# A change to a kernel

A Trainium2 kernel in raw Bass. Each change is traced through the code before it is run; then its result is given, and at the end why.

## The inputs

From the reference program:

~~~python
kernel_name = 'mk_gps_d1_gnn_r8_2e20fa'
~~~

The reference program's inputs, by name, type and shape:

~~~text
x: float32 [12500, 256]
src: int32 [212500]
dst: int32 [212500]
edge_weight: float32 [212500]
L0_gnn_W1: float32 [256, 256]
L0_gnn_b1: float32 [256]
L0_gnn_W2: float32 [256, 256]
L0_gnn_b2: float32 [256]
L0_gnn_eps: float32 [1]
L0_mix_w_qkv: float32 [768, 256, 5]
L0_mix_bn_gamma: float32 [768]
L0_mix_bn_beta: float32 [768]
L0_mix_w_dw: float32 [768, 1, 5]
L0_mix_w_pw: float32 [768, 32, 1]
L0_mix_w_res: float32 [256, 512, 1]
L0_mix_b_res: float32 [256]
L0_ffn_attention_mask: float32 [8, 1, 1, 512]
L0_ffn_wr: float32 [256, 1]
L0_ffn_br: float32 [1]
L0_ffn_w1: float32 [256, 1024]
L0_ffn_b1: float32 [1024]
L0_ffn_w2: float32 [1024, 256]
L0_ffn_b2: float32 [256]
~~~

## The kernel

This version passes the check below. Parts that the changes do not touch are left out, as marked.

~~~python
from contextlib import ExitStack
import numpy as np
import concourse.bass as bass
from concourse import mybir
ALU = mybir.AluOpType
ACT = mybir.ActivationFunctionType
F32 = mybir.dt.float32
I32 = mybir.dt.int32
BF16 = mybir.dt.bfloat16
AX_X = mybir.AxisListType.X
P = 128
D = 256
C = 2
QC = 6
HID = 1024
HC = HID // P
RING = 18
SEL_RING = 12
LEAD = 8
WINDOWS = 4
G = 7
LN_EPS = 1e-5
TINY = 1e-18
BALL = float(np.float32(1.0 - 1e-5))
AMAX = float(np.arctanh(np.float64(np.float32(1.0 - 1e-5))))
ATT_EPS = 1e-15
BIG = 1.0e6
LOWEST = -3.0e38
class Link:
    def __init__(self, eng, sem, per, i):
        self.eng, self.sem, self.per, self.n, self.i = eng, sem, per, 0, i
    def __call__(self, ins):
        self.n += 1
        ins.then_inc(self.sem, 1)
        self.eng.wait_ge(self.sem, self.i * self.per + self.n)
    def close(self):
        assert self.n == self.per, (self.n, self.per)
def build(nc, a, out):
    x, dst, edges = a["x"], a["dst"], a["edges"]
    N, E = x.shape[0], a["n_edges"]
    NT = -(-N // P)
    NS = NT // 2
    LAST = N - (NT - 1) * P
    ET = -(-E // P)
    EC = -(-ET // P)
    SLOTS = -(-E // (NT * P)) + 1
    STEP_SLOTS = 2 * SLOTS
    TURNS = STEP_SLOTS // RING
    WIN = SLOTS * P
    TOP = N // 2 - 1
    assert NT % (2 * G) == 0 and STEP_SLOTS % RING == 0 and STEP_SLOTS % SEL_RING == 0
    with ExitStack() as ctx:
        def sb(name, shape, dt=F32):
            return ctx.enter_context(nc.sbuf_tensor(name, shape, dt))
        def psum(name, shape, dt=F32):
            return ctx.enter_context(nc.psum_tensor(name, shape, dt))
        def sem(name):
            return ctx.enter_context(nc.semaphore(name))
        def dram(name, shape, dt=F32):
            return nc.dram_tensor(name, shape, dt, kind="Internal").ap()
# ... lines 61 to 68 left out
        msg = [rings[:, D * q:D * (q + 1)] for q in range(RING)]
        sel = [rings[:, RING * D + P * q:RING * D + P * (q + 1)] for q in range(SEL_RING)]
        rem_msg = sb("rem_msg", [P, D])
        rem_sel = sb("rem_sel", [P, P])
# ... lines 73 to 88 left out
        b1_col, br_col, eps_col, eps1_col = cols[:, 0:2], cols[:, 2:3], cols[:, 3:4], cols[:, 4:5]
# ... lines 90 to 94 left out
        def view(base, at, *shape):
            n = 1
            for s in shape:
                n *= s
            v = base[:, at:at + n]
            if len(shape) == 2:
                v = v.rearrange("p (a b) -> p a b", b=shape[1])
            if len(shape) == 3:
                v = v.rearrange("p (a b c) -> p a b c", b=shape[1], c=shape[2])
            return v
# ... lines 105 to 112 left out
        banks = [psum(f"bank{b}", [P, 512]) for b in range(5)]
        qkv = psum("qkv", [P, 3, 2, 2, P])
        agg = banks[3:5]
# ... lines 116 to 158 left out
            def load(dst_ap, src_ap):
                act.dma_start(dst_ap, src_ap).then_inc(params_landed, 16)
# ... lines 161 to 181 left out
        def tables_pool(pool):
            g = nc.gpsimd
            g.iota(iota[:, :], [[1, P]], base=0, channel_multiplier=0,
                   allow_small_or_imprecise_dtypes=True).then_inc(consts_ready, 1)
            g.iota(iota_m, [[1, EC * P]], base=0, channel_multiplier=0,
                   allow_small_or_imprecise_dtypes=True).then_inc(consts_ready, 1)
            g.iota(thr, [[0, 1]], base=0, channel_multiplier=P,
                   allow_small_or_imprecise_dtypes=True).then_inc(consts_ready, 1)
            g.memset(zeros, 0.0).then_inc(consts_ready, 1)
            g.memset(ones, 1.0).then_inc(consts_ready, 1)
# ... lines 192 to 195 left out
        N_CONST = 7
        def counted(eng, s, reg, by=1):
            eng.wait_ge(s, eng.snap(reg, min_val=1, max_val=1 << 20))
            eng.reg_add(reg, reg, by)
        def tables_vector(dve):
            v = nc.vector
            v.memset(att_eps_col, ATT_EPS)
            v.memset(tiny_col, TINY)
        def tables_ends(dve):
            v = nc.vector
            dve.wait_ge(rows_landed, 16)
            v.tensor_copy(rows, rows.bitcast(I32)).then_inc(rows_float, 1)
            dve.wait_ge(rows_float, 1)
            v.tensor_reduce(ends[:, 0, :], rows, AX_X, ALU.max)
            v.tensor_reduce(ends[:, 1, :], rows, AX_X, ALU.min).then_inc(ends_ready, 1)
            for k in range(2):
                dve.wait_ge(ends_turned, k + 1)
                v.tensor_copy(endsT[:EC, k, :], banks[k][0:EC, 0:P]).then_inc(ends_out, 1)
        def tables_chunks(dve):
            v = nc.vector
# ... lines 216 to 252 left out
        def tables_tensor(pe):
            pe.wait_ge(h0T_ready, 4 * G)
            pe.wait_ge(ends_ready, 1)
            for k in range(2):
                nc.tensor.transpose(banks[k][0:EC, 0:P], ends[:, k, :], ident[:, :]).then_inc(ends_turned, 1)
        LN_EXP_SET, GELU_SET = 6, 11
        def load_act_set(act, number):
            act.add_instruction(mybir.InstLoadActFuncSet(name=nc.get_next_instruction_name(), act_func_set_id=number,
                                                         engine=mybir.EngineType.Activation, ins=[], outs=[]))
# ... lines 262 to 272 left out
        NG = NT // G
# ... lines 274 to 277 left out
        NORM_LINKS = 9
        var_ready, rsqrt_seed = sem("var_ready"), sem("rsqrt_seed")
        act_norm_link = sem("act_norm_link")
        def norm_cols(h):
            pair = [view(st[h], 56 + 16 * q, 2, 8)[:, :, 0:G] for q in range(3)]
            return pair + [st[h][:, 104 + 8 * q:104 + 8 * q + G] for q in range(4)]
        def newton(v, link, y, x_, t):
            link(v.tensor_tensor(t, y, y, ALU.mult))
            link(v.scalar_tensor_tensor(t, t, -0.5, x_, ALU.mult, ALU.mult))
            link(v.scalar_tensor_tensor(y, t, 1.5, y, ALU.add, ALU.mult))
        def node_rows(t, first, n):
            if isinstance(first, int):
                r = t[first * P:(first + n) * P, :]
            else:
                r = t[bass.ds(first * P, n * P), :]
            return r.rearrange("(t p) d -> p t d", p=P)
        def norm_sync(sp):
            def load(g, h):
                sp.dma_start(xb[h], node_rows(x, g * G, G)).then_inc(x_landed[h], 16)
            def store(g, h):
                sp.dma_start(node_rows(xn_dram, g * G, G), xnb[h]).then_inc(xn_stored[h], 16)
# ... lines 299 to 373 left out
        def norm_scalar(act):
# ... lines 375 to 377 left out
            def rsqrt_table(g, h):
                var, y, t = norm_cols(h)[:3]
                link = Link(act, act_norm_link, 1, g)
                act.wait_ge(var_ready, g + 1)
                link(nc.scalar.activation(t, var, ACT.Ln))
                nc.scalar.activation(y, t, ACT.Exp, scale=-0.5).then_inc(rsqrt_seed, 1)
                link.close()
            def log(g, h):
                num, den, ln, s0 = norm_cols(h)[3:]
                act.wait_ge(ln_in, g + 1)
                nc.scalar.activation(ln, num, ACT.Ln).then_inc(ln_out, 1)
            def scale(g, h, k):
                s0 = norm_cols(h)[6]
                if k == 0:
                    act.wait_ge(s0_ready, g + 1)
                    if not (isinstance(g, int) and g < 2):
                        act.wait_ge(gram_used, g * G - G)
                nc.scalar.activation(hb[h][:, k], xnb[h][:, k], ACT.Copy, scale=s0[:, k:k + 1]).then_inc(h0_ready, 1)
            def copy(g, k):
                counted(act, h0_turned, turned)
                for c in range(C):
                    ins = nc.scalar.activation(h0T[:, c, bass.ds((g * G + k) * P, P)],
                                               turn_bank[k][:, c * P:(c + 1) * P],
                                               ACT.Copy, accum_out=h0_sums[:, c, bass.ds(g * G + k, 1)])
                ins.then_inc(h0T_ready, 1)
            def step(g, h):
                rsqrt_table(g + 1, 1 - h)
                for k in range(G):
                    copy(g, k)
                    if k == 2:
                        log(g + 1, 1 - h)
                    if k >= G - 3:
                        for m in range(2 * (k - (G - 3)), 2 * (k - (G - 3)) + 2):
                            scale(g + 1, 1 - h, m)
                scale(g + 1, 1 - h, G - 1)
# ... lines 413 to 422 left out
        def norm_tensor(pe):
            pe.wait_ge(consts_ready, N_CONST)
            for b in range(4):
                nc.tensor.matmul(gram[:, b * P:(b + 1) * P], zeros, zeros, start=(b == 0), stop=False,
                                 skip_group_check=True)
            def step(g, h, first):
                for k in range(G):
                    pe.wait_ge(h0_ready, g * G + (k + 1))
# ... lines 431 to 436 left out
                    for c in range(C):
                        ins = nc.tensor.matmul(gram[:, c * D:(c + 1) * D], hb[h][:, k, c * P:(c + 1) * P], hb[h][:, k],
                                               start=False, stop=False, skip_group_check=True)
                    ins.then_inc(gram_used, 1)
            step(0, 0, True)
            for g in range(1, 4):
                step(g, g % 2, False)
            tables_tensor(pe)
            pe.wait_ge(ends_out, 2)
            with pe.Fori(2, NG // 2) as u:
                step(u * 2, 0, False)
                step(u * 2 + 1, 1, False)
            nc.tensor.matmul(gram[:, 0:P], zeros, zeros, start=False, stop=True,
                             skip_group_check=True).then_inc(gram_done, 1)
        gsb = view(work, 0, C, D)
        gw = view(work, 512, C, QC * P)
# ... lines 453 to 457 left out
        def bn_scalar(act):
            link = Link(act, act_bn_link, 1, 0)
            act.wait_ge(bn_var_ready, 1)
            link(nc.scalar.activation(bn_t[:, 40:46], bn_t[:, 16:22], ACT.Ln))
            nc.scalar.activation(bn_y, bn_t[:, 40:46], ACT.Exp, scale=-0.5).then_inc(bn_seed, 1)
        act_bn_link = sem("act_bn_link")
        gw_banks = [[banks[0][:, :], banks[1][:, 0:D]], [banks[2][:, :], banks[3][:, 0:D]]]
        def bn_vector(dve):
            v = nc.vector
# ... lines 467 to 478 left out
            for q in range(QC):
                v.tensor_scalar(mixW[:, q, :], mixW[:, q, :], wdw[:, q:q + 1], None, ALU.mult)
            v.tensor_scalar(eps1_col, eps_col, 1.0, None, ALU.add)
            dve.wait_ge(gw_done, 1)
            for c in range(C):
# ... lines 484 to 486 left out
            dve.wait_ge(stat_done, 1)
            link(v.tensor_copy(hm, banks[4][:, 8:8 + QC]))
            link(v.tensor_tensor(t1, hm, hm, ALU.mult))
            link(v.tensor_tensor(t1, banks[4][:, 0:QC], t1, ALU.subtract))
            link(v.tensor_scalar(t1, t1, 0.0, LN_EPS, ALU.max, ALU.add))
            v.tensor_copy(t1, t1).then_inc(bn_var_ready, 1)
# ... lines 493 to 498 left out
        def bn_tensor(pe):
# ... lines 500 to 509 left out
            for q in range(QC):
                for c in range(C):
                    nc.tensor.matmul(banks[4][:, q:q + 1], gw[:, c, q * P:(q + 1) * P], ones[:, 0:1],
                                     start=(c == 0), stop=(c == C - 1))
                for c in range(C):
                    ins = nc.tensor.matmul(banks[4][:, 8 + q:9 + q], wqkvT[:, c, q * P:(q + 1) * P],
                                           bn_t[:, c:c + 1], start=(c == 0), stop=(c == C - 1))
            ins.then_inc(stat_done, 1)
        xin_both = view(work, 0, 2, D)
        xnin_both = view(work, 512, 2, D)
        xin = [xin_both[:, h] for h in range(2)]
        xnin = [xnin_both[:, h] for h in range(2)]
        h2T = view(work, 1024, QC, 2 * P)
        rk = view(work, 2560, 512)
# ... lines 524 to 526 left out
        outT = view(work, 4608, 4, P)
        ft = [view(work, 5120 + D * h, D) for h in range(2)]
        sup = [view(work, 5632 + D * h, D) for h in range(2)]
        supT = view(work, 6144, C, 2 * P)
        gT = view(work, 6144, C, 2 * P)
        u_row = view(work, 6656, D)
        x2_both = view(work, 6912, 2, D)
        x2b = [x2_both[:, h] for h in range(2)]
        rq = view(work, 7936, 512)
        x3T = view(work, 8560, C, 2 * P)
        hT = view(work, 9072, HC, 2 * P)
        sq_dump = view(work, 9072, QC * P).bitcast(BF16)
        sq_om = view(work, 9840, D).bitcast(BF16)
        sq_ft = [view(work, at_, P).bitcast(BF16) for at_ in (10096, 6144)]
        mix_s = [view(work, 8448 + 32 * h, 32) for h in range(2)]
        nsq = [m[:, 0:1] for m in mix_s]
        n3sq = [m[:, 2:3] for m in mix_s]
        s_col = [m[:, 4:5] for m in mix_s]
        c_col = [m[:, 5:6] for m in mix_s]
        s_y = [m[:, 6:7] for m in mix_s]
        s_t = [m[:, 8:9] for m in mix_s]
        n3_y = [m[:, 10:11] for m in mix_s]
        n3_t = [m[:, 11:12] for m in mix_s]
        pair_s = view(work, 8512, 48)
        n4sq, n4_y, n4_t, n4, e4, f4 = (pair_s[:, 2 * q:2 * q + 2] for q in range(6))
        tail_mv = view(pair_s, 16, 2, 2)
        tail_var, tail_y, tail_t, tail_acc = (pair_s[:, 20 + 2 * q:22 + 2 * q] for q in range(4))
        f_col = [f4[:, h:h + 1] for h in range(2)]
        tail_stats = [pair_s[:, 32 + 6 * h:38 + 6 * h] for h in range(2)]
        sumk = [m[:, 16:32] for m in mix_s]
        slot_used = sem("slot_used")
        msg_landed = [sem(f"msg_landed{q}") for q in range(RING)]
        sel_ready = sem("sel_ready")
        window_landed = [sem(f"window_landed{b}") for b in range(WINDOWS)]
        dst_ready = sem("dst_ready")
        rem_used, rem_edges_landed, rem_dst_ready, rem_ready, rem_landed = (
            sem("rem_used"), sem("rem_edges_landed"), sem("rem_dst_ready"), sem("rem_ready"), sem("rem_landed"))
        h1_done, h2_ready, s2_done, nsq_ready, s_ready = (
            sem("h1_done"), sem("h2_ready"), sem("s2_done"), sem("nsq_ready"), sem("s_ready"))
        vs_ready, v_read, om_ready, n3_ready = sem("vs_ready"), sem("v_read"), sem("om_ready"), sem("n3_ready")
        om_turned, outT_ready, ft_done, ft_read = (
            sem("om_turned"), sem("outT_ready"), sem("ft_done"), sem("ft_read"))
        n4_ready, n4c_ready, th_ready = sem("n4_ready"), sem("n4c_ready"), sem("th_ready")
        s_seed, var2_ready, var2_seed = sem("s_seed"), sem("var2_ready"), sem("var2_seed")
        act_mix_link, act_tail_link = sem("act_mix_link"), sem("act_tail_link")
        sup_ready, sup_turned, supT_ready = sem("sup_ready"), sem("sup_turned"), sem("supT_ready")
        w1_done, g1_ready, w2_done, w2_read = sem("w1_done"), sem("g1_ready"), sem("w2_done"), sem("w2_read")
        out_ready = sem("out_ready")
        xin_landed, xnin_landed = sem("xin_landed"), sem("xnin_landed")
        base_stored = sem("base_stored")
        x3_turned, x3T_ready, hid_done, hid_read = sem("x3_turned"), sem("x3T_ready"), sem("hid_done"), sem("hid_read")
        y_done, y_read = sem("y_done"), sem("y_read")
        mix_link, tail_link = sem("mix_link"), sem("tail_link")
        SUP_BANK, X3_BANK, W1_BANK, W2_BANK = banks[1], banks[2], banks[1], banks[2]
        H1_BANK, OUT_BANK, FT_BANK = (banks[0], banks[1], banks[0]), (banks[1], banks[2]), (banks[2], banks[1])
        HID_BANK, Y_BANK = [qkv_flat[:, q % 3] for q in range(4)], banks[0]
        PE_AT = dict(sup=0, x3=0, qkv=(0, 10), w1=1, h1=(12, 17, 20), w2=4, outT=(13, 23), ft=(16, 27), hid=(23, 23,
                     27, 29), y=(31, 32, 32, 35))
        DVE_AT = dict(scale=(5, 10), out=(6, 13), c=(12, 18), ft=(14, 29), sup=(27, 0), n4=1, f=4, y=5, x=3,
                      combine=(6, 12), rstd=16, tail_out=(20, 24), stage=(0, 27))
        FFN_AT, m_next = {}, 0
        for i in range(2, NS):
            if i % 9 != 8:
                FFN_AT[i], m_next = m_next, m_next + 1
        LATE = list(range(m_next, NS))
        ran = lambda i: sum(k <= i for k in FFN_AT)
        def x3_rows(m, h):
            return h0T[:, h, 2 * m * P:2 * (m + 1) * P]
        def after(eng, s, v):
            if not (isinstance(v, int) and v <= 0):
                eng.wait_ge(s, v)
        def row_range(t, first, n):
            return t[bass.ds(first, n), :] if not isinstance(first, int) else t[first:first + n, :]
        def both_rows(t, i):
            return t[2 * i * P:2 * (i + 1) * P].rearrange("(t p) d -> p t d", p=P)
        def load_xn(eng, i):
            after(eng, sup_ready, 2 * i)
            eng.dma_start(xnin_both, both_rows(xn_dram, i)).then_inc(xnin_landed, 16)
        def load_x(eng, j):
            after(eng, w2_read, 2 * j)
            if j < NS - 1:
                eng.dma_start(xin_both, both_rows(x, j)).then_inc(xin_landed, 16)
            else:
                eng.dma_start(xin_both[:, 0], x[(NT - 2) * P:(NT - 1) * P]).then_inc(xin_landed, 16)
                eng.dma_start(xin_both[:LAST, 1], x[(NT - 1) * P:N]).then_inc(xin_landed, 16)
        def store_rows(eng, j):
            eng.wait_ge(out_ready, 2 * j + 2)
            if j < NS - 1:
                eng.dma_start(both_rows(out, j), x2_both).then_inc(base_stored, 16)
            else:
                eng.dma_start(out[(NT - 2) * P:(NT - 1) * P], x2_both[:, 0]).then_inc(base_stored, 16)
                eng.dma_start(out[(NT - 1) * P:N], x2_both[:LAST, 1]).then_inc(base_stored, 16)
        def load_window(eng, t):
            first = eng.value_load(bounds[0:1, 2 * t:2 * t + 1], min_val=0, max_val=ET * P)
            after(eng, slot_used, RING + (t - WINDOWS + 1) * SLOTS)
            eng.dma_start(window[t % WINDOWS][:, :, :].rearrange("p k c -> p (k c)"),
                          edges[bass.ds(first * 3, 3 * WIN)].rearrange("(p n) -> p n", p=P)
                          ).then_inc(window_landed[t % WINDOWS], 16)
        def main_sync(sp):
            sp.wait_ge(bounds_landed, 16)
            for t in range(4):
                load_window(sp, t)
            sp.wait_ge(bn_ready, 1)
            load_xn(sp, 0)
# ... lines 631 to 639 left out
        def main_pool(pool):
# ... lines 641 to 647 left out
            def rem_chunk(t):
# ... lines 649 to 654 left out
                pool.reg_add(rem_in, rem_in, 16)
                nc.gpsimd.indirect_dma_start(out=rem_msg[:, :], out_offset=None, in_=xn_dram[:, :],
                                             in_offset=bass.IndirectOffsetOnAxis(ap=rem_edges[:, 0:1], axis=0)
                                             ).then_inc(rem_landed, 16)
                nc.gpsimd.tensor_scalar(rem_dst[:, :], rem_edges[:, 1:2], float(-P * t), None, ALU.add
                                        ).then_inc(rem_dst_ready, 1)
                counted(pool, rem_dst_ready, rem_turn)
                nc.gpsimd.tensor_scalar(rem_sel[:, :], iota[:, :], rem_dst[:, :], rem_edges[:, 2:3].bitcast(F32),
                                        ALU.is_equal, ALU.mult).then_inc(rem_ready, 1)
            rem_turn = pool.alloc_register("rem_turn_p")
            pool.reg_mov(rem_turn, 1)
            for t in range(NT):
                pool.wait_ge(window_landed[t % WINDOWS], 16 * (t // WINDOWS + 1))
                for k in range(SLOTS):
                    q = (t * SLOTS + k) % RING
                    pool.wait_ge(slot_used, t * SLOTS + k + 1)
                    nc.gpsimd.indirect_dma_start(
                        out=msg[q][:, :], out_offset=None, in_=xn_dram[:, :],
                        in_offset=bass.IndirectOffsetOnAxis(ap=window[t % WINDOWS][:, k, 0:1], axis=0)
                    ).then_inc(msg_landed[q], 16)
# ... lines 675 to 681 left out
        def main_scalar(act):
            s = nc.scalar
            def mix_norms(i, h):
                act.wait_ge(s2_done, i * 2 + (h + 1))
                s.activation(sq_dump, qkv.rearrange("p r i s c -> p (r i s c)"),
                             ACT.Square, accum_out=nsq[h]).then_inc(nsq_ready, 1)
            def mix_s_seed(i, h, link):
                act.wait_ge(nsq_ready, i * 2 + (h + 1))
                link(s.activation(s_t[h], nsq[h], ACT.Ln, bias=tiny_col))
                s.activation(s_y[h], s_t[h], ACT.Exp, scale=-0.5).then_inc(s_seed, 1)
            def mix_v(i, h, link):
                act.wait_ge(s_ready, i * 2 + (h + 1))
                after(act, om_ready, i * 2 + h)
                q_in, k_in, v_in = (qkv[:, role].rearrange("p i s c -> p (i s c)") for role in range(3))
                link(s.activation(om, v_in, ACT.Square, scale=s_col[h], bias=att_eps_col))
                link(s.activation(om, om, ACT.Ln))
                s.activation(om, om, ACT.Exp, scale=-1.0)
                s.activation(vs, v_in, ACT.Identity, scale=s_col[h], bias=att_eps_col).then_inc(vs_ready, 1)
                s.activation(v_raw, v_in, ACT.Copy)
                s.activation(rk, k_in, ACT.Relu)
                s.activation(rq, q_in, ACT.Relu).then_inc(v_read, 1)
            def mix_n3(i, h, link):
                act.wait_ge(om_ready, i * 2 + (h + 1))
                link(s.activation(sq_om, om, ACT.Square, accum_out=n3sq[h]))
                link(s.activation(n3_t[h], n3sq[h], ACT.Ln, bias=tiny_col))
                s.activation(n3_y[h], n3_t[h], ACT.Exp, scale=-0.5).then_inc(n3_ready, 1)
            def mix_outT(i, h):
                act.wait_ge(om_turned, i * 2 + (h + 1))
                after(act, ft_done, i * 2 + h)
                s.activation(outT.rearrange("p c n -> p (c n)"), OUT_BANK[h][:, :], ACT.Copy
                             ).then_inc(outT_ready, 1)
            def mix_n4(i, h):
                act.wait_ge(ft_read, i * 2 + (h + 1))
                return s.activation(sq_ft[h], ft[h], ACT.Square, accum_out=n4sq[:, h:h + 1])
            def mix_n4_seed(i, link):
                after(act, w2_done, i)
                link(mix_n4(i, 1))
                link(s.activation(n4_t, n4sq, ACT.Ln, bias=tiny_col))
                s.activation(n4_y, n4_t, ACT.Exp, scale=-0.5).then_inc(n4_ready, 1)
            def mix_exp(i):
                act.wait_ge(n4c_ready, i + 1)
                s.activation(e4, n4, ACT.Exp, scale=-2.0).then_inc(th_ready, 1)
            def tail_var_seed(j, link):
                act.wait_ge(var2_ready, j + 1)
                link(s.activation(tail_t, tail_var, ACT.Ln))
                s.activation(tail_y, tail_t, ACT.Exp, scale=-0.5).then_inc(var2_seed, 1)
            def tail_supT(j):
                act.wait_ge(sup_turned, j + 1)
                after(act, w2_done, j)
                s.activation(supT.rearrange("p c n -> p (c n)"), SUP_BANK[:, :], ACT.Copy).then_inc(supT_ready, 1)
            def tail_g1(j):
                act.wait_ge(w1_done, j + 1)
                for c in range(C):
                    ins = s.activation(gT[:, c], W1_BANK[:, c * D:(c + 1) * D], ACT.Relu, bias=b1_col[:, c:c + 1])
                ins.then_inc(g1_ready, 1)
            def ffn_x3T(m):
                act.wait_ge(x3_turned, m + 1)
                after(act, hid_done, 4 * m)
                s.activation(x3T.rearrange("p c n -> p (c n)"), X3_BANK[:, :], ACT.Copy).then_inc(x3T_ready, 1)
            def ffn_gelu(m, q):
                act.wait_ge(hid_done, 4 * m + (q + 1))
                after(act, y_done, m)
                for e in range(2):
                    k = 2 * q + e
                    ins = s.activation(hT[:, k], HID_BANK[q][:, e * D:(e + 1) * D], ACT.Gelu_apprx_tanh,
                                       bias=fb1[:, k:k + 1])
                ins.then_inc(hid_read, 1)
            def ffn(m):
                for q in range(4):
                    ffn_gelu(m, q)
            def mix_h2(i, q):
                after(act, s2_done, i * 2)
                act.wait_ge(h1_done, i * 3 + (q + 1))
                for e in range(2):
                    k = 2 * q + e
                    ins = s.activation(h2T[:, k], H1_BANK[q][:, e * D:(e + 1) * D], ACT.Relu,
                                       scale=bn_a[:, k:k + 1], bias=bn_b[:, k:k + 1])
                ins.then_inc(h2_ready, 1)
            def step(i, j, m):
                mix = Link(act, act_mix_link, 10, i)
                tail = Link(act, act_tail_link, 3, j)
                last = i == NS - 1
                if j >= 0:
                    mix_n4_seed(j, tail)
# ... lines 766 to 778 left out
                mix_v(i, 1, mix)
                if not last:
                    mix_h2(i + 1, 0)
                if j >= 0:
                    tail_var_seed(j, tail)
                    tail.close()
                mix_n4(i, 0)
                if not last:
                    mix_h2(i + 1, 1)
                    mix_h2(i + 1, 2)
# ... lines 789 to 818 left out
        MIX_LINKS, TAIL_LINKS = 24, 19
        def y_rows(m):
            return h0T[:, :, 2 * m * P:2 * (m + 1) * P]
        def ffn_result(m):
            nc.vector.wait_ge(y_done, m + 1)
            nc.vector.tensor_tensor(y_rows(m), Y_BANK[:, :].rearrange("p (t d) -> p t d", d=D),
                                    fb2_row[:, :].unsqueeze(1).broadcast_to([P, 2, D]), ALU.add).then_inc(y_read, 1)
        def main_vector(dve):
            v = nc.vector
            def start_tile(t):
                b = t % WINDOWS
                after(dve, slot_used, RING + (t - WINDOWS + 1) * SLOTS)
                dve.wait_ge(window_landed[b], 16 * (t // WINDOWS + 1))
                v.tensor_scalar(window_dst[b][:, :], window[b][:, :, 1], float(-P * t), None, ALU.add
                                ).then_inc(dst_ready, 1)
            def edge(i, k):
                t = 2 * i + k // SLOTS
                b = t % WINDOWS
                after(dve, slot_used, RING - SEL_RING + i * STEP_SLOTS + k + 1)
                if k % SLOTS == 0:
                    dve.wait_ge(dst_ready, t + 1)
                v.tensor_scalar(sel[k % SEL_RING], iota[:, :], window_dst[b][:, k % SLOTS:k % SLOTS + 1],
                                window[b][:, k % SLOTS, 2:3].bitcast(F32), ALU.is_equal, ALU.mult
                                ).then_inc(sel_ready, 1)
            def mix_scale(i, h, link):
                dve.wait_ge(s_seed, i * 2 + (h + 1))
                newton(v, link, s_y[h], nsq[h], s_t[h])
                v.tensor_scalar(s_col[h], s_y[h], AMAX, 1.0, ALU.mult, ALU.min).then_inc(s_ready, 1)
            def mix_recip(i, h, link):
                dve.wait_ge(vs_ready, i * 2 + (h + 1))
                link(v.tensor_tensor(om, om, vs, ALU.mult))
                v.tensor_tensor(vs, vs, om, ALU.mult)
            def mix_ratio(i, h, link):
                dve.wait_ge(v_read, i * 2 + (h + 1))
                link(v.scalar_tensor_tensor(v_raw, v_raw, s_col[h], om, ALU.mult, ALU.mult))
                link(v.scalar_tensor_tensor(v_raw, vs, 2.0, v_raw, ALU.subtract, ALU.mult))
            def mix_om(i, h, link):
                v.tensor_reduce(sumk[h], rk.rearrange("p (g d) -> p g d", d=32), AX_X, ALU.add)
                link(v.scalar_tensor_tensor(om, rq, -1.0, v_raw, ALU.mult, ALU.mult))
                v.tensor_tensor(om.rearrange("p (g d) -> p g d", d=32), om.rearrange("p (g d) -> p g d", d=32),
                                sumk[h].unsqueeze(2).broadcast_to([P, 16, 32]), ALU.mult).then_inc(om_ready, 1)
            def mix_c(i, h, link):
                dve.wait_ge(n3_ready, i * 2 + (h + 1))
                newton(v, link, n3_y[h], n3sq[h], n3_t[h])
                link(v.tensor_tensor(n3_t[h], s_col[h], s_col[h], ALU.mult))
                link(v.scalar_tensor_tensor(c_col[h], n3_y[h], AMAX, n3_t[h], ALU.mult, ALU.min))
            def mix_ft(i, h):
                dve.wait_ge(ft_done, i * 2 + (h + 1))
                v.scalar_tensor_tensor(ft[h], FT_BANK[h][:, 0:D], c_col[h], bres_row[:, :],
                                       ALU.mult, ALU.add).then_inc(ft_read, 1)
            def mix_n4(i, link):
                dve.wait_ge(n4_ready, i + 1)
                newton(v, link, n4_y, n4sq, n4_t)
                v.tensor_tensor(n4, n4sq, n4_y, ALU.mult).then_inc(n4c_ready, 1)
            def mix_f(i, link):
                dve.wait_ge(th_ready, i + 1)
                link(v.tensor_scalar(n4_t, e4, 1.0, None, ALU.add))
                v.tensor_scalar(e4, e4, -1.0, 1.0, ALU.mult, ALU.add)
                link(v.reciprocal(n4_t, n4_t))
                link(v.tensor_tensor(e4, e4, n4_t, ALU.mult))
                link(v.scalar_tensor_tensor(f4, e4, BALL, n4_y, ALU.min, ALU.mult))
            def take_sup(i, h):
                dve.wait_ge(slot_used, RING + (2 * i + h + 1) * SLOTS)
                dve.wait_ge(xnin_landed, i * 16 + 16)
                after(dve, sup_turned, i)
                v.scalar_tensor_tensor(sup[h], xnin[h], eps1_col, agg[h][:, 0:D], ALU.mult, ALU.add
                                       ).then_inc(sup_ready, 1)
            def add_b2(j, link):
                dve.wait_ge(xin_landed, j * 16 + 16 + (16 if j == NS - 1 else 0))
                link(v.tensor_tensor(xin_both, xin_both, b2_row[:, :].unsqueeze(1).broadcast_to([P, 2, D]), ALU.add))
            def combine(j, h, link):
                dve.wait_ge(w2_done, j + 1)
                after(dve, base_stored, j * 16)
                v.tensor_tensor(u_row, xin[h], W2_BANK[:, h * D:(h + 1) * D], ALU.add).then_inc(w2_read, 1)
                dve.wait_ge(w2_read, j * 2 + (h + 1))
                link(v.scalar_tensor_tensor(x2b[h], ft[h], f_col[h], u_row, ALU.mult, ALU.add))
                v.bn_stats(tail_stats[h], x2b[h]).then_inc(stats_ready, 1)
                dve.wait_ge(stats_ready, NG + 2 * j + h + 1)
                link(v.bn_aggr(tail_mv[:, h], tail_stats[h]))
            def tail_variance(j):
                v.tensor_scalar(tail_var, tail_mv[:, :, 1], LN_EPS, None, ALU.add).then_inc(var2_ready, 1)
            def tail_rstd(j, link):
                dve.wait_ge(var2_seed, j + 1)
                newton(v, link, tail_y, tail_var, tail_t)
            def tail_out(j, h, link):
                x3 = x3_rows(j, h)
                link(v.tensor_scalar(x3, x2b[h], tail_mv[:, h, 0:1], tail_y[:, h:h + 1], ALU.subtract, ALU.mult))
                v.tensor_tensor_reduce(u_row, x3, wr_row[:, :], 1.0, 0.0, ALU.mult, ALU.add, tail_acc[:, h:h + 1])
                link(v.tensor_tensor(x2b[h], x2b[h], x3, ALU.add))
                v.tensor_scalar(route_w[:, j * 2 + h:j * 2 + h + 1], tail_acc[:, h:h + 1], br_col, None, ALU.add
                                ).then_inc(out_ready, 1)
            def step(i, j, mm):
                mix = Link(dve, mix_link, MIX_LINKS, i)
                tail = Link(dve, tail_link, TAIL_LINKS, j)
                last = i == NS - 1
                for k in range(STEP_SLOTS):
                    ahead = k + LEAD
                    nxt = ahead >= STEP_SLOTS
                    if not (last and nxt):
                        edge(i + nxt, ahead % STEP_SLOTS)
                    if k == DVE_AT["stage"][0]:
                        start_tile(2 * i + 1)
                    if k == DVE_AT["stage"][1] and not last:
                        start_tile(2 * i + 2)
                    if j >= 0:
                        if k == DVE_AT["sup"][1]:
                            take_sup(j, 1)
                        if k == DVE_AT["n4"]:
                            mix_n4(j, tail)
                        if k == DVE_AT["y"] and mm is not None:
                            ffn_result(mm)
                        if k == DVE_AT["f"]:
                            mix_f(j, tail)
                        if k == DVE_AT["x"]:
                            add_b2(j, tail)
                        for h in range(2):
                            if k == DVE_AT["combine"][h]:
                                combine(j, h, tail)
                                if h == 1:
                                    tail_variance(j)
                        if k == DVE_AT["rstd"]:
                            tail_rstd(j, tail)
                        for h in range(2):
                            if k == DVE_AT["tail_out"][h]:
                                tail_out(j, h, tail)
                    for h in range(2):
                        if k == DVE_AT["scale"][h]:
                            mix_scale(i, h, mix)
                        if k == DVE_AT["out"][h]:
                            mix_recip(i, h, mix)
                        if k == DVE_AT["out"][h] + 1:
                            mix_ratio(i, h, mix)
                        if k == DVE_AT["out"][h] + 2:
                            mix_om(i, h, mix)
                        if k == DVE_AT["c"][h]:
                            mix_c(i, h, mix)
                        if k == DVE_AT["ft"][h]:
                            mix_ft(i, h)
                    if k == DVE_AT["sup"][0]:
                        take_sup(i, 0)
                mix.close()
                if j >= 0:
                    tail.close()
            dve.wait_ge(bounds_landed, 16)
            start_tile(0)
            for k in range(LEAD):
                edge(0, k)
            for i in range(NS):
                step(i, i - 1, FFN_AT.get(i - 1))
            j = NS - 1
            tail = Link(dve, tail_link, TAIL_LINKS, j)
            take_sup(j, 1)
            mix_n4(j, tail)
            ffn_result(LATE[0] - 1)
            mix_f(j, tail)
            add_b2(j, tail)
            combine(j, 0, tail)
            combine(j, 1, tail)
            tail_variance(j)
            tail_rstd(j, tail)
            tail_out(j, 0, tail)
            tail_out(j, 1, tail)
            tail.close()
            ffn_result(LATE[0])
        def main_tensor(pe):
            te = nc.tensor
            rem = pe.alloc_register("rem_t")
            pe.reg_mov(rem, 1)
            def remainder(i, h):
                def body():
                    r = pe.snap(rem, min_val=1, max_val=1 << 20)
                    pe.wait_ge(rem_ready, r)
                    pe.wait_ge(rem_landed, r * 16)
                    te.matmul(agg[h][:, 0:D], rem_sel[:, :], rem_msg[:, :], start=False, stop=False,
                              skip_group_check=True).then_inc(rem_used, 1)
                    pe.reg_add(rem, rem, 1)
                t = i * 2 + h
                more = pe.value_load(bounds[0:1, 2 * t + 1:2 * t + 2], min_val=0, max_val=ET)
                with pe.If(more > 0):
                    with pe.Fori(0, more):
                        body()
            def edge(i, k):
                h, q = k // SLOTS, k % RING
                first, last = k % SLOTS == 0, k % SLOTS == SLOTS - 1
                if first:
                    after(pe, sup_ready, i * 2 + (h - 1))
                if last:
                    remainder(i, h)
                pe.wait_ge(sel_ready, i * STEP_SLOTS + (k + 1))
                pe.wait_ge(msg_landed[q], i * (16 * TURNS) + 16 * (k // RING + 1))
                te.matmul(agg[h][:, 0:D], sel[k % SEL_RING], msg[q], start=first, stop=last,
                          skip_group_check=True).then_inc(slot_used, 1)
            def mix_h1(i, q):
                if q == 0:
                    after(pe, y_read, ran(i - 2))
                elif q == 1:
                    after(pe, outT_ready, i * 2 - 1)
                else:
                    pe.wait_ge(h2_ready, i * 3 + 1)
                for e in range(2):
                    k = 2 * q + e
                    for c in range(C):
                        ins = te.matmul(H1_BANK[q][:, e * D:(e + 1) * D], wqkvT[:, c, k * P:(k + 1) * P],
                                        h0T[:, c, 2 * i * P:2 * (i + 1) * P], start=(c == 0), stop=(c == C - 1))
                ins.then_inc(h1_done, 1)
            def mix_qkv(i, h):
                pe.wait_ge(h2_ready, i * 3 + 3)
                after(pe, v_read, i * 2 + h)
                for k in range(QC):
                    lhs = h2T[:, k, h * P:(h + 1) * P]
                    te.transpose(qkv[:, k // 2, k % 2, 0, :], lhs, ident[:, :])
                    ins = te.matmul(qkv[:, k // 2, k % 2, 1, :], lhs, mixW[:, k, :], start=True, stop=True)
                ins.then_inc(s2_done, 1)
            def mix_outT(i, j, h):
                pe.wait_ge(om_ready, i * 2 + (h + 1))
                if h == 0:
                    after(pe, g1_ready, j + 1)
                else:
                    pe.wait_ge(ft_read, i * 2 + 1)
                for c in range(4):
                    ins = te.transpose(OUT_BANK[h][:, c * P:(c + 1) * P], om[:, c * P:(c + 1) * P], ident[:, :])
                ins.then_inc(om_turned, 1)
            def mix_ft(i, j, h):
                pe.wait_ge(outT_ready, i * 2 + (h + 1))
                if h == 0:
                    after(pe, w2_read, j * 2 + 2)
                elif i < NS - 1:
                    pe.wait_ge(h2_ready, i * 3 + 5)
                for c in range(4):
                    ins = te.matmul(FT_BANK[h][:, 0:D], outT[:, c], wresT[:, c], start=(c == 0), stop=(c == 3))
                ins.then_inc(ft_done, 1)
            def tail_supT(j):
                pe.wait_ge(sup_ready, j * 2 + 2)
                pe.wait_ge(ft_read, j * 2 + 2)
                for h in range(2):
                    for c in range(C):
                        ins = te.transpose(SUP_BANK[:, (2 * c + h) * P:(2 * c + h + 1) * P], sup[h][:, c * P:(c + 1) * P],
                                           ident[:, :])
                ins.then_inc(sup_turned, 1)
            def tail_w1(j):
                pe.wait_ge(supT_ready, j + 1)
                for o in range(C):
                    for c in range(C):
                        ins = te.matmul(W1_BANK[:, o * D:(o + 1) * D], w1T[:, c, o * P:(o + 1) * P], supT[:, c],
                                        start=(c == 0), stop=(c == C - 1))
                ins.then_inc(w1_done, 1)
            def tail_w2(j, turned):
                pe.wait_ge(g1_ready, j + 1)
                after(pe, x3T_ready, turned)
                for h in range(2):
                    for c in range(C):
                        ins = te.matmul(W2_BANK[:, h * D:(h + 1) * D], gT[:, c, h * P:(h + 1) * P], w2T[:, c],
                                        start=(c == 0), stop=(c == C - 1))
                ins.then_inc(w2_done, 1)
            def ffn_turn(m, i):
                pe.wait_ge(out_ready, 2 * m + 2)
                pe.wait_ge(outT_ready, 2 * i)
                if m > LATE[0]:
                    pe.wait_ge(w2_read, 2 * NS)
                    pe.wait_ge(x3T_ready, m)
                for h in range(2):
                    for c in range(C):
                        ins = te.transpose(X3_BANK[:, (2 * c + h) * P:(2 * c + h + 1) * P],
                                           x3_rows(m, h)[:, c * P:(c + 1) * P], ident[:, :])
                ins.then_inc(x3_turned, 1)
            def ffn_hidden(m, q, i):
                if q == 0:
                    pe.wait_ge(x3T_ready, m + 1)
                    pe.wait_ge(v_read, 2 * min(i + 1, NS))
                    after(pe, hid_read, m * 4)
                elif q == 3:
                    pe.wait_ge(hid_read, m * 4 + 1)
                for e in range(2):
                    k = 2 * q + e
                    for c in range(C):
                        ins = te.matmul(HID_BANK[q][:, e * D:(e + 1) * D], fw1[:, c, k * P:(k + 1) * P], x3T[:, c],
                                        start=(c == 0), stop=(c == C - 1))
                ins.then_inc(hid_done, 1)
            def ffn_project(m, q, i):
                pe.wait_ge(hid_read, m * 4 + (q + 1))
                if q == 0:
                    pe.wait_ge(h2_ready, 3 * min(i + 2, NS))
                    after(pe, y_read, m)
                for e in range(2):
                    k = 2 * q + e
                    for h in range(2):
                        ins = te.matmul(Y_BANK[:, h * D:(h + 1) * D], hT[:, k, h * P:(h + 1) * P], fw2[:, k],
                                        start=(k == 0 and h == 0), stop=(k == HC - 1), skip_group_check=True)
                if q == 3:
                    ins.then_inc(y_done, 1)
            def step(i, j, m):
                for k in range(STEP_SLOTS):
                    edge(i, k)
                    if j >= 0:
                        if k == PE_AT["sup"]:
                            tail_supT(j)
                        if k == PE_AT["x3"] and m is not None:
                            ffn_turn(m, i)
                        if k == PE_AT["w1"]:
# ... lines 1118 to 1120 left out
                    for h in range(2):
                        if k == PE_AT["qkv"][h]:
                            mix_qkv(i, h)
                        if k == PE_AT["outT"][h]:
                            mix_outT(i, j, h)
                        if k == PE_AT["ft"][h]:
                            mix_ft(i, j, h)
                    for q in range(3):
                        if k == PE_AT["h1"][q] and i < NS - 1:
                            mix_h1(i + 1, q)
                    if m is not None:
# ... lines 1132 to 1137 left out
            pe.wait_ge(bn_ready, 1)
            te.matmul(agg[0][:, 0:1], ident[:, :], ident[:, 0:1], start=True, stop=True).then_inc(slot_used, RING)
            te.matmul(agg[0][:, 0:1], ident[:, :], ident[:, 0:1], start=True, stop=True).then_inc(rem_used, 1)
            for q in range(3):
                mix_h1(0, q)
# ... lines 1143 to 1150 left out
            def choice(m):
                nonlocal counted_rounds
                if m > LATE[0] and counted_rounds < len(ROUND_TRIES):
                    pe.wait_ge(cnt_ready, counted_rounds + 1)
                    n = ROUND_TRIES[counted_rounds]
                    te.matmul(banks[3][:, 0:n], all_ones, cnts[:, 0:n], start=True, stop=True).then_inc(tot_done, 1)
                    counted_rounds += 1
                elif m > LATE[0] and counted_rounds == len(ROUND_TRIES):
# ... lines 1159 to 1161 left out
                    te.matmul(banks[4][:, 0:NT], below, eq, start=True, stop=True)
                    te.matmul(banks[4][:, P:P + NT], all_ones, eq, start=True, stop=True).then_inc(prefix_done, 1)
                    counted_rounds += 1
            for m in LATE:
# ... lines 1166 to 1181 left out
        BITS, WIDE = 31, 3
        ROUNDS = (BITS - 1) // WIDE
        TRIES = 2 ** WIDE - 1
        steps = [1 << (BITS - 1)] + [k << (BITS - 1 - WIDE * (n + 1)) for n in range(ROUNDS) for k in range(1, TRIES + 1)]
        assert ROUNDS * WIDE == BITS - 1
        ROUND_TRIES = [1, 1] + [TRIES] * ROUNDS
        VISITS = 4
# ... lines 1189 to 1204 left out
        def only_nodes(pool, dst_ap, src_ap):
            return nc.gpsimd.affine_select(out=dst_ap, in_=src_ap, compare_op=ALU.is_ge, fill=LOWEST, base=N - 1,
                                           pattern=[[-P, NT]], channel_multiplier=-1)
        def route_pool(pool):
            pool.wait_ge(slot_used, RING + NT * SLOTS)
            nc.gpsimd.memset(all_ones, 1.0).then_inc(route_consts, 1)
            pool.wait_ge(route_consts, 1)
# ... lines 1212 to 1220 left out
        def ranks(v, link, counts):
            link(v.tensor_copy(pre, counts[:, 0:NT]))
            link(v.tensor_tensor_scan(incl, all_ones[:, 0:NT], counts[:, P:P + NT], 0.0, ALU.mult, ALU.add))
            link(v.tensor_tensor(pre, pre, incl, ALU.add))
            link(v.tensor_tensor(pre, pre, counts[:, P:P + NT], ALU.subtract))
        def route_vector(dve):
# ... lines 1227 to 1239 left out
            dve.wait_ge(vv_ready, 1)
            def search(turn, first, n):
                step = Link(dve, bit_link, 5, turn)
                values, low = bits[:, first:first + n], bits_f[:, first:first + 1]
# ... lines 1244 to 1269 left out
        CH = 7
        NCH = NT // CH
# ... lines 1272 to 1274 left out
        HOMES = len(flat)
# ... lines 1276 to 1279 left out
        def home(c):
            return flat[c % HOMES]
        def last_sync(sp):
            def parts(c):
                if c < NCH - 1:
                    return [(out[c * CH * P:(c + 1) * CH * P].rearrange("(t p) d -> p t d", p=P), home(c))]
                first = c * CH * P
                return [(out[first:first + (CH - 1) * P].rearrange("(t p) d -> p t d", p=P), home(c)[:, 0:CH - 1]),
                        (out[first + (CH - 1) * P:N], home(c)[:LAST, CH - 1])]
            def load(c):
                for rows_, buf in parts(c):
                    sp.dma_start(buf, rows_).then_inc(row_landed[c], 16)
            def store(c):
                sp.wait_ge(row_ready, c + 1)
                for rows_, buf in parts(c):
                    sp.dma_start(rows_, buf).then_inc(row_stored[c], 16)
            sp.wait_ge(base_stored, 16 * NS + 16)
            sp.wait_ge(w2_done, NS)
# ... lines 1298 to 1326 left out
        def _(sp):
            norm_sync(sp)
            main_sync(sp)
            last_sync(sp)
        @block.gpsimd
        def _(pool):
            tables_pool(pool)
            tables_load(pool)
            main_pool(pool)
            route_pool(pool)
        @block.scalar
        def _(act):
            params_act(act)
            norm_scalar(act)
            bn_scalar(act)
            main_scalar(act)
        @block.vector
        def _(dve):
            tables_vector(dve)
            stats_turn = dve.alloc_register("stats_turn")
            dve.reg_mov(stats_turn, 1)
            norm_vector(dve, stats_turn)
            bn_vector(dve)
            main_vector(dve)
            route_vector(dve)
            last_vector(dve)
        @block.tensor
        def _(pe):
            norm_tensor(pe)
            bn_tensor(pe)
            main_tensor(pe)
def kernel(**inputs):
    import concourse.bacc as bacc
    from concourse.bass_utils import run_bass_kernel_spmd
    A = {k: np.ascontiguousarray(v) for k, v in inputs.items()}
# ... lines 1362 to 1370 left out
    def roles(w, axis):
        s = w.shape
        w = w.reshape(s[:axis] + (8, 3, 32) + s[axis + 1:])
        return np.swapaxes(w, axis, axis + 1).reshape(s)
# ... lines 1375 to 1393 left out
    for name, arr in laid.items():
        arr = np.ascontiguousarray(arr)
        arrays["in_" + name] = arr
        args[name] = nc.dram_tensor("in_" + name, arr.shape, mybir.dt.from_np(arr.dtype), kind="ExternalInput").ap()
    args["n_edges"] = n_edges
    out = nc.dram_tensor("out", A["x"].shape, F32, kind="ExternalOutput").ap()
# ... lines 1400 to 1403 left out
~~~

## The check

Each version is built for the chip and then run in the instruction-level simulator with its race detector on. The run must end, and the outputs must be finite and agree with the reference within bounds. A version can fail by a data race, a semaphore race, a deadlock, NaN or inf, wrong values, a read of memory that it has not written, or a refusal by the build. The simulator fills memory that was never written with NaN and refuses most reads of bytes that still belong to an earlier tile.

## Change 1, to the kernel above

~~~diff
--- before.py
+++ after.py
@@ -570,6 +570,7 @@
         s_seed, var2_ready, var2_seed = sem("s_seed"), sem("var2_ready"), sem("var2_seed")
         act_mix_link, act_tail_link = sem("act_mix_link"), sem("act_tail_link")
         sup_ready, sup_turned, supT_ready = sem("sup_ready"), sem("sup_turned"), sem("supT_ready")
+        sup_half = sem("sup_half")
         w1_done, g1_ready, w2_done, w2_read = sem("w1_done"), sem("g1_ready"), sem("w2_done"), sem("w2_read")
         out_ready = sem("out_ready")
         xin_landed, xnin_landed = sem("xin_landed"), sem("xnin_landed")
@@ -582,7 +583,7 @@
         HID_BANK, Y_BANK = [qkv_flat[:, q % 3] for q in range(4)], banks[0]
         PE_AT = dict(sup=0, x3=0, qkv=(0, 10), w1=1, h1=(12, 17, 20), w2=4, outT=(13, 23), ft=(16, 27), hid=(23, 23,
                      27, 29), y=(31, 32, 32, 35))
-        DVE_AT = dict(scale=(5, 10), out=(6, 13), c=(12, 18), ft=(14, 29), sup=(27, 0), n4=1, f=4, y=5, x=3,
+        DVE_AT = dict(scale=(5, 10), out=(6, 13), c=(12, 18), ft=(14, 29), sup=(17, 0), n4=1, f=4, y=5, x=3,
                       combine=(6, 12), rstd=16, tail_out=(20, 24), stage=(0, 27))
         FFN_AT, m_next = {}, 0
         for i in range(2, NS):
@@ -881,8 +882,10 @@
                 dve.wait_ge(slot_used, RING + (2 * i + h + 1) * SLOTS)
                 dve.wait_ge(xnin_landed, i * 16 + 16)
                 after(dve, sup_turned, i)
-                v.scalar_tensor_tensor(sup[h], xnin[h], eps1_col, agg[h][:, 0:D], ALU.mult, ALU.add
-                                       ).then_inc(sup_ready, 1)
+                v.scalar_tensor_tensor(sup[h], xnin[h], eps1_col, agg[0][:, h * D:(h + 1) * D], ALU.mult, ALU.add
+                                       ).then_inc(sup_half, 1)
+                dve.wait_ge(sup_half, 2 * i + h + 1)
+                v.tensor_tensor(sup[h], sup[h], agg[1][:, h * D:(h + 1) * D], ALU.add).then_inc(sup_ready, 1)
             def add_b2(j, link):
                 dve.wait_ge(xin_landed, j * 16 + 16 + (16 if j == NS - 1 else 0))
                 link(v.tensor_tensor(xin_both, xin_both, b2_row[:, :].unsqueeze(1).broadcast_to([P, 2, D]), ALU.add))
@@ -989,7 +992,7 @@
                     r = pe.snap(rem, min_val=1, max_val=1 << 20)
                     pe.wait_ge(rem_ready, r)
                     pe.wait_ge(rem_landed, r * 16)
-                    te.matmul(agg[h][:, 0:D], rem_sel[:, :], rem_msg[:, :], start=False, stop=False,
+                    te.matmul(agg[0][:, h * D:(h + 1) * D], rem_sel[:, :], rem_msg[:, :], start=False, stop=False,
                               skip_group_check=True).then_inc(rem_used, 1)
                     pe.reg_add(rem, rem, 1)
                 t = i * 2 + h
@@ -1001,13 +1004,17 @@
                 h, q = k // SLOTS, k % RING
                 first, last = k % SLOTS == 0, k % SLOTS == SLOTS - 1
                 if first:
-                    after(pe, sup_ready, i * 2 + (h - 1))
+                    after(pe, sup_ready, i * 2 + h)
                 if last:
                     remainder(i, h)
                 pe.wait_ge(sel_ready, i * STEP_SLOTS + (k + 1))
                 pe.wait_ge(msg_landed[q], i * (16 * TURNS) + 16 * (k // RING + 1))
-                te.matmul(agg[h][:, 0:D], sel[k % SEL_RING], msg[q], start=first, stop=last,
-                          skip_group_check=True).then_inc(slot_used, 1)
+                for r in range(2):
+                    for e in range(2):
+                        rows_, cols_ = slice(64 * r, 64 * r + 64), slice(64 * e, 64 * e + 64)
+                        ins = te.matmul(agg[r][cols_, h * D:(h + 1) * D], sel[k % SEL_RING][rows_, cols_], msg[q][rows_],
+                                        start=first, stop=last, skip_group_check=True, tile_position=(64 * r, 64 * e))
+                ins.then_inc(slot_used, 1)
             def mix_h1(i, q):
                 if q == 0:
                     after(pe, y_read, ran(i - 2))
~~~

### Trace

1. The hunks in order.
 - New semaphore `sup_half`.
 - `DVE_AT["sup"]` goes from (27, 0) to (17, 0).
 - `take_sup`: one VectorE instruction becomes two. The first reads `agg[0]` columns hD..hD+D, the second adds `agg[1]` at the same columns, with a `sup_half` wait between.
 - `remainder`: output moves from `agg[h][:, 0:D]` to `agg[0][:, h*D:(h+1)*D]`.
 - PE `edge`: the first-slot wait becomes `sup_ready` at 2i+h. One 128x128 matmul becomes four 64x64 ones with `tile_position`, r choosing the bank (banks[3] or banks[4]) and e the output partitions. `slot_used` is incremented on the fourth only.

2. Sizes. `PE_AT` reaches 35 and `STEP_SLOTS` must divide by RING=18, so STEP_SLOTS=36 and SLOTS=18 fit the printed positions. D=256, so columns 0:256 and 256:512 fill one 512-fp32 bank exactly. `agg = banks[3:5]` holds both.

3. Are the tiles legal? For r=1, e=0 the stationary operand is `sel[...][64:128, 0:64]`, the moving one `msg[q][64:128]`, the output `agg[1][0:64, ...]`, the position (64, 0). Row equals the SBUF start partition and column equals the PSUM start partition, as the Trainium skill (TensorE: Matmul & The Clock Gate) requires. The other three match likewise. K=64, M=64 and N=256 stay within a bank. How the builder takes fp32 operands with a tile position is not shown.

4. Is the sum right? Out[64e+m] must be the sum over 128 edge rows of sel[row, 64e+m]·msg[row]. r=0 gives rows 0..63 in banks[3], and r=1 gives rows 64..127 in banks[4]. `take_sup` adds both to eps1·xnin. The remainder matmul contracts all 128 rows into banks[3], counted once. The result is algebraically unchanged.

5. Do `start` flags destroy anything? `first_mm` clears bits over the whole bank on the quadrants written. At k=0 the four matmuls clear quadrants 0-1 and 2-3 of each bank, each exactly once per bank. At k=18 the h=1 group clears bits of columns 0:256 too, but the h=0 group closed at k=17 and the data stay. `remainder(i, 0)` runs just before the matmul at k=17, while its bits are still set; `remainder(i, 1)` runs before k=35. No two groups are open at once. The suspicion closes.

6. Two row tiles into one bank at once? The PSUM page says different row tiles must not access one bank together. Here r=0 writes banks[3] only and r=1 banks[4] only. The full-array remainder writes banks[3], but it shares row groups with the r=0 tiles, so it is not a disjoint row tile. No pair of disjoint row tiles meets in a bank.

7. Does VectorE read a bank while PE writes it? Formerly h=0 and h=1 were in separate banks; now both halves use both. PE at (i, h=1) waits `sup_ready` ≥ 2i+1, which is `take_sup(i,0)` complete. At (i+1, h=0) it waits 2i+2, `take_sup(i,1)` complete. In the other direction, `take_sup(i,0)` waits `slot_used` ≥ 18+(2i+1)·18: i=0 gives 36, the initial 18 plus 18 slots. PE's next write to either bank is edge 18, which is blocked by the wait. For i=0, h=0 the wait is skipped, and `bn_ready` stands before. So every read is fenced both ways.

8. Is one `slot_used` on the last of four enough? MATMULs complete in program order, and the TensorE page calls a single increment on the last tile sound. Sel and msg reuse by VectorE and Pool therefore still follows all four reads. Totals stay one per slot.

9. The new VectorE pair. `sup_half` reaches 2i+h+1 after the first instruction; the values 1, 2, 3, 4 follow the calls (0,0), (0,1), (1,0), (1,1). The second instruction reads `sup[h]` after that wait, so the same-engine read-after-write is fenced. `sup_ready` from the second implies the first read finished. Each instruction has one PSUM input.

10. Deadlock at k=17? VectorE there has issued `edge(i, 25)`, which waits 6+36i+26 = 36i+32, meaning 14 slots of step i used; PE can use 18. Sel 0..17 were issued by VectorE k=9. So `take_sup(i,0)` is reachable if PE reaches edge 17. PE needs before it: `mix_outT` at 13 (om from VectorE k=8), `mix_ft` at 16 (`w2_read` from VectorE k=12), `mix_h1` q=0 at 12 (`y_read` from k=5). All precede VectorE k=17.

11. Does VectorE before k=17 need PE past edge 18? `mix_ft` at 14 needs PE 16. `tail_rstd` at 16 needs ScalarE's `tail_var_seed`, printed after `mix_v(i, 1)` and `mix_h2(i+1, 0)`; those need PE qkv at 10 and h1 at 12. ScalarE lines 766-778 are left out, but `mix_recip(i,1)` at VectorE 13 already needs `mix_v(i,1)`, so they could never depend on PE edge 23 and beyond (sel 23 is issued at VectorE 15). Among the printed positions, only h1 q=2 at 20 lies in 18..22, and its printed consumer comes after `tail_var_seed`. With the old position 27, edge 35 would have asked for 24 slots while PE stood at 18; the move to 17 avoids this.

12. The other end: `take_sup(i,1)` at k=0 of step i+1 follows `edge(i+1, 8)`, which waits 36(i+1)+15, three short of all 36 slots of step i. PE has all its sel by then and reaches edge 35 without it. The last step skips look-ahead edges and calls `take_sup(NS-1,1)` after the loop; no PE edge follows it.

13. Is xnin there by k=17? `load_xn(i)` needs `sup_ready` ≥ 2i, given at VectorE k=0 of step i. The Sync queue's order, lines 631-639, is left out. A store of step j=i-1 queued ahead (`out_ready` at VectorE k=24) would close a cycle; that is not shown. Sup[0] reuse is fenced by `sup_turned` ≥ i, from PE k=0 of step i.

14. Later users of banks 3 and 4: `choice` waits `cnt_ready`; its increment lies in unprinted lines, and `route_vector` follows `main_vector` on VectorE, after the last read.

15. Weighing: no printed line gives a fault. The riskiest new access is VectorE reading both banks whose other half PE writes next; `after(pe, sup_ready, i * 2 + h)` closes it. Remaining doubt is the unseen Sync order and the builder's view of fp32 tiles. The forecast is a pass.

Verdict before the run: it passes the check (chance of passing: 77 in 100).

### Result

The version passed the check. It also gave the right result on a Trainium2 chip.

## Why change 1 passed

A near version failed with a data race:

~~~text
PsumBankConflict: PSUM bank conflict (core 0): DVE READ(bank3) and the earlier PE WRITE(bank3) both use PSUM bank 3, partitions 0-31, and nothing orders them: the earlier instruction is PE instruction #602 and engine DVE is only synchronized with PE instructions through #589.
Prior Instruction I-31868 :  PE Matmult wait:S[msg_landed9]>=32 out=[dt.float32@bank3_set+256:[[512, 64], [1, 256]]] in=[dt.float32@rings_set+2304:[[6144, 64], [1, 256]], dt.float32@rings_set+4992:[[6144, 64], [1, 64]]] start_tensor_calc=False stop_tensor_calc=False tile_size=(64, 64) tile_position=(0, 0) 
[cut]
~~~

From that version to this one (the hunks that bear on the fault; 2 others are left out):

~~~diff
--- before.py
+++ after.py
@@ -583,5 +584,5 @@
         PE_AT = dict(sup=0, x3=0, qkv=(0, 10), w1=1, h1=(12, 17, 20), w2=4, outT=(13, 23), ft=(16, 27), hid=(23, 23,
                      27, 29), y=(31, 32, 32, 35))
-        DVE_AT = dict(scale=(5, 10), out=(6, 13), c=(12, 18), ft=(14, 29), sup=(27, 0), n4=1, f=4, y=5, x=3,
+        DVE_AT = dict(scale=(5, 10), out=(6, 13), c=(12, 18), ft=(14, 29), sup=(17, 0), n4=1, f=4, y=5, x=3,
                       combine=(6, 12), rstd=16, tail_out=(20, 24), stage=(0, 27))
         FFN_AT, m_next = {}, 0
@@ -882,6 +883,8 @@
                 dve.wait_ge(xnin_landed, i * 16 + 16)
                 after(dve, sup_turned, i)
-                v.scalar_tensor_tensor(sup[h], xnin[h], eps1_col, agg[h][:, 0:D], ALU.mult, ALU.add
-                                       ).then_inc(sup_ready, 1)
+                v.scalar_tensor_tensor(sup[h], xnin[h], eps1_col, agg[0][:, h * D:(h + 1) * D], ALU.mult, ALU.add
+                                       ).then_inc(sup_half, 1)
+                dve.wait_ge(sup_half, 2 * i + h + 1)
+                v.tensor_tensor(sup[h], sup[h], agg[1][:, h * D:(h + 1) * D], ALU.add).then_inc(sup_ready, 1)
             def add_b2(j, link):
                 dve.wait_ge(xin_landed, j * 16 + 16 + (16 if j == NS - 1 else 0))
@@ -1002,5 +1005,5 @@
                 first, last = k % SLOTS == 0, k % SLOTS == SLOTS - 1
                 if first:
-                    after(pe, sup_ready, i * 2 + (h - 1))
+                    after(pe, sup_ready, i * 2 + h)
                 if last:
                     remainder(i, h)
@@ -1008,7 +1011,8 @@
                 pe.wait_ge(msg_landed[q], i * (16 * TURNS) + 16 * (k // RING + 1))
                 for r in range(2):
-                    for cc in range(2):
-                        ins = te.matmul(banks[3 + r][64 * cc:64 * cc + 64, h * D:(h + 1) * D], sel[k % SEL_RING][64 * r:64 * r + 64, 64 * cc:64 * cc + 64], msg[q][64 * r:64 * r + 64], start=first and h == 0, stop=last,
-                          skip_group_check=True, tile_position=(64 * r, 64 * cc))
+                    for e in range(2):
+                        rows_, cols_ = slice(64 * r, 64 * r + 64), slice(64 * e, 64 * e + 64)
+                        ins = te.matmul(agg[r][cols_, h * D:(h + 1) * D], sel[k % SEL_RING][rows_, cols_], msg[q][rows_],
+                                        start=first, stop=last, skip_group_check=True, tile_position=(64 * r, 64 * e))
                 ins.then_inc(slot_used, 1)
             def mix_h1(i, q):
~~~

The riskiest point is that both halves of a step now use both accumulator banks. While VectorE drains half h, PE's next half would write the same bank at other columns. By the PSUM page the hazard goes by bank and 32-partition quadrant, so disjoint columns do not help.

The line that keeps it right is `after(pe, sup_ready, i * 2 + h)`: PE opens half h=1 only after both reads of half 0. The second read's `sup_ready` follows the `sup_half` wait, so it covers both banks.

The near version kept `after(pe, sup_ready, i * 2 + (h - 1))`, which for i=0, h=1 is 0 and waits for nothing. Its message fits slot k=27 of step 0: column offset 256 is h=1, rings 2304 is `msg[9]`, 4992 is `sel[3]`, and `msg_landed9>=32` is the second turn. The DVE read is likely `take_sup(0, 0)` at the old position 27; the message does not name it. Its slot wait of 36 covers only slots 0 to 17.

In the kernel before the change the same weaker wait sufficed because each half had its own bank.

The tighter wait also forces the move away from 27. With 27, PE would stop after 18 slots, and VectorE would stop at `mix_c(0, 1)` at k=18: its `n3_ready` comes on ScalarE after `mix_h2(1, 2)`, which needs PE's `mix_h1` at 20. Even without that, `edge(0, 30)` at k=22 needs 19 slots (not run).

The trace in hindsight. The forecast was right. Step 7 decided it: 18+(0+1)·18 = 36 fences VectorE's read, and `sup_ready` ≥ 2i+1 fences PE's next write. Steps 10 and 11 excluded the deadlock: 32-18 = 14 slots needed of 18 available. Step 7 (`bn_ready`), step 11 (ScalarE lines), step 13 (Sync order) and step 14 (`choice`) touched left-out lines; all but step 7 said so. The pass settles that no cycle through the unseen Sync order stopped this run and that the builder takes these fp32 64x64 tiles; the chip's right result shows the tiled sums hold there as well.

To carry over. When accumulation groups that had separate PSUM banks are made to share them, check that the writer's wait now covers the drain of the immediately preceding group, and that the drain comes early enough for the draining engine's own look-ahead not to need slots behind that wait.
